# Edge phase: running maxima, edge weights and rescaled segment sums moved from SBUF staging buffers into PSUM

A Trainium2 kernel in raw Bass, reviewed for correctness before it was run.

## The reference

~~~python
import numpy as np
import jax
import jax.numpy as jnp
def _softmax(x, axis=-1):
    return jax.nn.softmax(x, axis=axis)
def _gelu(x):
    return jax.nn.gelu(x, approximate=True)
def _silu(x):
    return jax.nn.silu(x)
def _sigmoid(x):
    return jax.nn.sigmoid(x)
def _layernorm(x, axis=-1, eps=1e-05):
    m = jnp.mean(x, axis=axis, keepdims=True)
    v = jnp.var(x, axis=axis, keepdims=True)
    return (x - m) / jnp.sqrt(v + eps)
def _scatter_add(tgt, idx, src, axis=0):
    return tgt.at[idx].add(src)
def _segment_sum(src, seg, n):
    return jax.ops.segment_sum(src, seg, n)
kernel_name = 'mk_gps_d1_gnn_r8_c4d255'
def setup_inputs(seed: int=0):
    np.random.seed(seed)
    _w = jnp.asarray
    def _rec_inputs():
        import jax
        import jax.numpy as jnp
        _gk = jax.random.key(seed)
        x = -0.0003713 + 1 * jax.random.normal(jax.random.fold_in(_gk, 1), (6250, 256), jnp.float32)
        _s = jax.random.randint(jax.random.fold_in(_gk, 2), (100000,), 0, 6250, jnp.int32)
        _d = jax.random.randint(jax.random.fold_in(_gk, 3), (100000,), 0, 6250, jnp.int32)
        _loop = jnp.arange(6250, dtype=jnp.int32)
        src = jnp.concatenate([_s, _d, _loop])
        dst = jnp.concatenate([_d, _s, _loop])
        _o = jnp.argsort(dst, stable=True)
        src = src[_o]
        dst = dst[_o]
        edge_attr_16 = -0.00010739 + 0.99994 * jax.random.normal(jax.random.fold_in(_gk, 12), (206250, 16), jnp.float32)
        edge_attr_4 = jax.random.uniform(jax.random.fold_in(_gk, 13), (206250, 4), jnp.float32, 0.0, 1)
        return (x, src, dst, edge_attr_16, edge_attr_4)
    x, src, dst, edge_attr_16, edge_attr_4 = _rec_inputs()
    def _L0_gnn_setup():
        import jax, jax.numpy as jnp
        import numpy as np
        N = 6250
        E = 100000
        IN_DIM = 256
        H = 8
        D = 32
        T = 4
        F = 16
        NEG_SLOPE = 0.2
        key = jax.random.key(seed)
        ks = jax.random.split(key, 9)
        feat = jax.random.normal(ks[0], (N, IN_DIM), dtype=jnp.float32)
        e_pro = jax.random.normal(ks[1], (E, F), dtype=jnp.float32)
        mask = jax.random.uniform(ks[2], (E, T), dtype=jnp.float32)
        W_n = jax.random.normal(ks[3], (IN_DIM, H * D), dtype=jnp.float32) * (1.0 / np.sqrt(IN_DIM))
        attn_l = jax.random.normal(ks[4], (H, D, T), dtype=jnp.float32) * 0.1
        attn_r = jax.random.normal(ks[5], (H, D, T), dtype=jnp.float32) * 0.1
        attn_m = jax.random.normal(ks[6], (H, F, T), dtype=jnp.float32) * 0.1
        src = jax.random.randint(ks[7], (E,), 0, N, dtype=jnp.int32)
        dst = jax.random.randint(ks[8], (E,), 0, N, dtype=jnp.int32)
        return {'feat': feat, 'e_pro': e_pro, 'mask': mask, 'W_n': W_n, 'attn_l': attn_l, 'attn_r': attn_r, 'attn_m': attn_m, 'src': src, 'dst': dst}
    _L0_gnn_all = _L0_gnn_setup()
    _L0_gnn_in = {k: v for k, v in _L0_gnn_all.items() if k in ('W_n', 'attn_l', 'attn_r', 'attn_m')}
    del _L0_gnn_all
    def _L0_mix_setup():
        import jax, jax.numpy as jnp
        import numpy as np
        HEADS = 8
        DIM_HEAD = 32
        SCALE = DIM_HEAD ** (-0.5)
        EPS = 1e-05
        def _layernorm_gamma(x, gamma):
            mu = jnp.mean(x, axis=-1, keepdims=True)
            var = jnp.var(x, axis=-1, keepdims=True)
            return (x - mu) * jax.lax.rsqrt(var + EPS) * gamma
        key = jax.random.key(seed)
        k1, k2, k3 = jax.random.split(key, 3)
        B, N, D = (8, 2048, 256)
        hidden = HEADS * DIM_HEAD
        x = jax.random.normal(k1, (B, N, D), dtype=jnp.float32)
        Wqkv = jax.random.normal(k2, (D, 3 * hidden), dtype=jnp.float32) * D ** (-0.5)
        Wout = jax.random.normal(k3, (hidden, D), dtype=jnp.float32) * hidden ** (-0.5)
        gamma = jnp.ones((D,), dtype=jnp.float32)
        return {'x': x, 'Wqkv': Wqkv, 'Wout': Wout, 'gamma': gamma}
    _L0_mix_all = _L0_mix_setup()
    _L0_mix_in = {k: v for k, v in _L0_mix_all.items() if k in ('Wqkv', 'Wout', 'gamma')}
    del _L0_mix_all
    def _L0_ffn_setup():
        import jax, jax.numpy as jnp
        import numpy as np
        BN_EPS = 0.001
        def _bn(h, g, b, m, v):
            return g * (h - m) * jax.lax.rsqrt(v + BN_EPS) + b
        key = jax.random.key(seed)
        ks = jax.random.split(key, 8)
        B, F, Df = (256, 64, 256)
        E, H, D = (8, 256, 256)
        s1 = 1.0 / np.sqrt(Df)
        s2 = 1.0 / np.sqrt(H)
        return {'x': jax.random.normal(ks[0], (B, F, Df), jnp.float32), 'Wr': jax.random.normal(ks[1], (Df, E), jnp.float32) * s1, 'br': jnp.zeros((E,), jnp.float32), 'W1': jax.random.normal(ks[2], (E, Df, H), jnp.float32) * s1, 'b1': jnp.zeros((E, H), jnp.float32), 'g1': jnp.ones((E, H), jnp.float32), 'be1': jnp.zeros((E, H), jnp.float32), 'm1': jnp.zeros((E, H), jnp.float32), 'v1': jnp.ones((E, H), jnp.float32), 'W2': jax.random.normal(ks[3], (E, H, H), jnp.float32) * s2, 'b2': jnp.zeros((E, H), jnp.float32), 'g2': jnp.ones((E, H), jnp.float32), 'be2': jnp.zeros((E, H), jnp.float32), 'm2': jnp.zeros((E, H), jnp.float32), 'v2': jnp.ones((E, H), jnp.float32), 'Wo': jax.random.normal(ks[4], (E, H, D), jnp.float32) * s2, 'bo': jnp.zeros((E, D), jnp.float32)}
    _L0_ffn_all = _L0_ffn_setup()
    _L0_ffn_in = {k: v for k, v in _L0_ffn_all.items() if k in ('Wr', 'br', 'W1', 'b1', 'g1', 'be1', 'm1', 'v1', 'W2', 'b2', 'g2', 'be2', 'm2', 'v2', 'Wo', 'bo')}
    del _L0_ffn_all
    return {'x': x, 'src': src, 'dst': dst, 'edge_attr_16': edge_attr_16, 'edge_attr_4': edge_attr_4, 'L0_gnn_W_n': _L0_gnn_in['W_n'], 'L0_gnn_attn_l': _L0_gnn_in['attn_l'], 'L0_gnn_attn_r': _L0_gnn_in['attn_r'], 'L0_gnn_attn_m': _L0_gnn_in['attn_m'], 'L0_mix_Wqkv': _L0_mix_in['Wqkv'], 'L0_mix_Wout': _L0_mix_in['Wout'], 'L0_mix_gamma': _L0_mix_in['gamma'], 'L0_ffn_Wr': _L0_ffn_in['Wr'], 'L0_ffn_br': _L0_ffn_in['br'], 'L0_ffn_W1': _L0_ffn_in['W1'], 'L0_ffn_b1': _L0_ffn_in['b1'], 'L0_ffn_g1': _L0_ffn_in['g1'], 'L0_ffn_be1': _L0_ffn_in['be1'], 'L0_ffn_m1': _L0_ffn_in['m1'], 'L0_ffn_v1': _L0_ffn_in['v1'], 'L0_ffn_W2': _L0_ffn_in['W2'], 'L0_ffn_b2': _L0_ffn_in['b2'], 'L0_ffn_g2': _L0_ffn_in['g2'], 'L0_ffn_be2': _L0_ffn_in['be2'], 'L0_ffn_m2': _L0_ffn_in['m2'], 'L0_ffn_v2': _L0_ffn_in['v2'], 'L0_ffn_Wo': _L0_ffn_in['Wo'], 'L0_ffn_bo': _L0_ffn_in['bo']}
def reference(x, src, dst, edge_attr_16, edge_attr_4, L0_gnn_W_n, L0_gnn_attn_l, L0_gnn_attn_r, L0_gnn_attn_m, L0_mix_Wqkv, L0_mix_Wout, L0_mix_gamma, L0_ffn_Wr, L0_ffn_br, L0_ffn_W1, L0_ffn_b1, L0_ffn_g1, L0_ffn_be1, L0_ffn_m1, L0_ffn_v1, L0_ffn_W2, L0_ffn_b2, L0_ffn_g2, L0_ffn_be2, L0_ffn_m2, L0_ffn_v2, L0_ffn_Wo, L0_ffn_bo):
    import jax
    import jax.numpy as jnp
    def _L0_gnn_ref(feat, e_pro, mask, W_n, attn_l, attn_r, attn_m, src, dst):
        import jax, jax.numpy as jnp
        import numpy as np
        N = 6250
        E = 100000
        IN_DIM = 256
        H = 8
        D = 32
        T = 4
        F = 16
        NEG_SLOPE = 0.2
        feat_src = (feat @ W_n).reshape(N, H, D)
        el = jnp.einsum('nhd,hdt->nht', feat_src, attn_l)
        er = jnp.einsum('nhd,hdt->nht', feat_src, attn_r)
        em = jnp.einsum('ef,hft->eht', e_pro, attn_m)
        left = jnp.einsum('eht,et->eh', el[src], mask)
        right = jnp.einsum('eht,et->eh', er[dst], mask)
        em_e = jnp.einsum('eht,et->eh', em, mask)
        e = (left + right + em_e) / 3.0
        e = jnp.where(e > 0, e, NEG_SLOPE * e)
        e_max = jax.ops.segment_max(e, dst, num_segments=N)
        e_exp = jnp.exp(e - e_max[dst])
        e_sum = jax.ops.segment_sum(e_exp, dst, num_segments=N)
        a = e_exp / e_sum[dst]
        msg = feat_src[src] * a[:, :, None]
        rst = jax.ops.segment_sum(msg, dst, num_segments=N)
        return rst.reshape(N, H * D)
    def _L0_mix_ref(x, Wqkv, Wout, gamma):
        import jax, jax.numpy as jnp
        import numpy as np
        HEADS = 8
        DIM_HEAD = 32
        SCALE = DIM_HEAD ** (-0.5)
        EPS = 1e-05
        def _layernorm_gamma(x, gamma):
            mu = jnp.mean(x, axis=-1, keepdims=True)
            var = jnp.var(x, axis=-1, keepdims=True)
            return (x - mu) * jax.lax.rsqrt(var + EPS) * gamma
        B, N, D = x.shape
        qkv = x @ Wqkv
        q, k, v = jnp.split(qkv, 3, axis=-1)
        def to_heads(t):
            return t.reshape(B, N, HEADS, DIM_HEAD).transpose(0, 2, 1, 3)
        q, k, v = map(to_heads, (q, k, v))
        q = jax.nn.softmax(q, axis=-1) * SCALE
        k = jax.nn.softmax(k, axis=2)
        context = jnp.einsum('bhnd,bhne->bhde', k, v)
        out = jnp.einsum('bhde,bhnd->bhne', context, q)
        out = out.transpose(0, 2, 1, 3).reshape(B, N, HEADS * DIM_HEAD)
        out = out @ Wout
        return _layernorm_gamma(out, gamma)
    def _L0_ffn_ref(x, Wr, br, W1, b1, g1, be1, m1, v1, W2, b2, g2, be2, m2, v2, Wo, bo):
        import jax, jax.numpy as jnp
        import numpy as np
        BN_EPS = 0.001
        def _bn(h, g, b, m, v):
            return g * (h - m) * jax.lax.rsqrt(v + BN_EPS) + b
        feat = jnp.mean(x, axis=0)
        w = jax.nn.softmax(feat @ Wr + br, axis=-1)
        h = jnp.einsum('bfd,edh->bfeh', x, W1) + b1
        h = jax.nn.relu(_bn(h, g1, be1, m1, v1))
        h = jnp.einsum('bfeh,ehk->bfek', h, W2) + b2
        h = jax.nn.relu(_bn(h, g2, be2, m2, v2))
        y = jnp.einsum('bfeh,ehd->bfed', h, Wo) + bo
        return jnp.einsum('bfed,fe->bfd', y, w)
    xn = _layernorm(x, axis=-1)
    x = x + _L0_gnn_ref(xn, edge_attr_16, edge_attr_4, L0_gnn_W_n, L0_gnn_attn_l, L0_gnn_attn_r, L0_gnn_attn_m, src, dst) + _L0_mix_ref(xn[None], L0_mix_Wqkv, L0_mix_Wout, L0_mix_gamma)[0]
    x = x + _L0_ffn_ref(_layernorm(x, axis=-1)[None], L0_ffn_Wr, L0_ffn_br, L0_ffn_W1, L0_ffn_b1, L0_ffn_g1, L0_ffn_be1, L0_ffn_m1, L0_ffn_v1, L0_ffn_W2, L0_ffn_b2, L0_ffn_g2, L0_ffn_be2, L0_ffn_m2, L0_ffn_v2, L0_ffn_Wo, L0_ffn_bo)[0]
    return x
_drawn_inputs = setup_inputs
def setup_inputs(seed=0):
    import zlib
    import numpy as np
    out = dict(_drawn_inputs(seed))
    spreads = {'L0_mix_gamma': (1.0, 0.2),
     'L0_ffn_br': (0.0, 0.341),
     'L0_ffn_b1': (0.0, 0.407),
     'L0_ffn_g1': (1.0, 0.2),
     'L0_ffn_be1': (0.0, 0.422),
     'L0_ffn_m1': (0.0, 0.403),
     'L0_ffn_v1': (1.0, 0.6),
     'L0_ffn_b2': (0.0, 0.287),
     'L0_ffn_g2': (1.0, 0.2),
     'L0_ffn_be2': (0.0, 0.307),
     'L0_ffn_m2': (0.0, 0.296),
     'L0_ffn_v2': (1.0, 0.6),
     'L0_ffn_bo': (0.0, 0.1)}
    factors = {'edge_attr_16': 3.168,
     'edge_attr_4': 2.792,
     'L0_gnn_attn_r': 3.562,
     'L0_gnn_attn_m': 3.044}
    for name, (base, spread) in spreads.items():
        noise = np.random.default_rng([zlib.crc32(name.encode()), seed]).standard_normal(out[name].shape)
        drawn = base * np.exp(spread * noise) if base else spread * noise
        out[name] = jnp.asarray(drawn.astype(out[name].dtype))
    for name, factor in factors.items():
        out[name] = (out[name] * factor).astype(out[name].dtype)
    return out
~~~

## The kernel before

This version passed the check below.

Parts that the change does not touch are left out, as marked.

~~~python
from contextlib import ExitStack
import concourse.bass as bass
from concourse import mybir
F32 = mybir.dt.float32
BF16 = mybir.dt.bfloat16
I32 = mybir.dt.int32
U16 = mybir.dt.uint16
F32R = mybir.dt.float32r
ALU = mybir.AluOpType
ACT = mybir.ActivationFunctionType
AX_X = mybir.AxisListType.X
RMAX = bass.bass_isa.ReduceOp.max
P = 128
N = 6250
NT = -(-N // P)
NP = NT * P
LAST = N - (NT - 1) * P
D = 256
KD = D // P
H = 8
DH = D // H
T = 4
HT = H * T
F = 16
E = 206250
C = 8
GE = C * P
G = -(-E // GE)
EP = G * GE
PAD_DST = 8191
V = G + NT - 1
VK = -(-V // P)
VP = VK * P
ROW = D + HT
HW = DH + 1
SUMS = H * HW + H
SLOTS = 4
EARLY = 6
NEG = -1.0e30
SLOPE = 0.2
THIRD = 1.0 / 3.0
FIRST = 6
LN_EPS = 1e-5
BN_EPS = 1e-3
SCALE = DH ** -0.5
X = 8
EL = EP // P
class Kit:
    def __init__(self, nc, ctx):
        self.nc, self.ctx = nc, ctx
    def sb(self, name, shape, dt=F32):
        return self.ctx.enter_context(self.nc.sbuf_tensor(name, shape, dt))
    def ps(self, name, shape, dt=F32):
        return self.ctx.enter_context(self.nc.psum_tensor(name, shape, dt))
    def sem(self, name):
        return self.ctx.enter_context(self.nc.semaphore(name))
# ... lines 57 to 75 left out
def phase_nodes(nc, io, scr):
    with ExitStack() as ctx:
# ... lines 78 to 176 left out
        def _(sp):
            loads = [
# ... lines 179 to 181 left out
                (wout[:, :, :], io["Wout"].rearrange("(c p) n -> p c n", p=P)),
                (gamma[:, :], io["gamma"].rearrange("(a n) -> a n", a=1).broadcast_to([P, D])),
            ]
            for dst, src in loads:
                sp.dma_start(dst, src).then_inc(weights_in, 16)
            sp.wait_ge(zeroed, 1)
            for h in range(H):
                rows = slice(DH * (h % 4), DH * (h % 4) + DH)
                for side, name in enumerate(("attn_l", "attn_r")):
                    sp.dma_start(bd[rows, h // 4, HT * side + T * h:HT * side + T * h + T],
# ... lines 192 to 238 left out
        def _(act):
# ... lines 240 to 264 left out
            def exp_kq(t, s):
                act.wait_ge(ksub, t + 1)
                act.activation(kexp[:, s, :], kexp[:, s, :], ACT.Exp).then_inc(kexp_ok, 1)
                q = qtile[:, row_of(t), :].rearrange("p a n -> p (a n)")
                act.wait_ge(qsub, t + 1)
                act.activation(q, q, ACT.Exp).then_inc(qexp, 1)
            tiles(act, (exp_kq, 0))
            def turn_q(t, s):
# ... lines 273 to 281 left out
        def _(dve):
# ... lines 283 to 320 left out
            def shift(t, s):
# ... lines 322 to 328 left out
                dve.wait_ge(qmax_ok, t + 1)
                dve.tensor_tensor(q, q, qmax[:, s, :].unsqueeze(2).broadcast_to([P, H, DH]),
                                  ALU.subtract).then_inc(qsub, 1)
            def sum_q(t, s):
# ... lines 333 to 342 left out
            for c in range(KD):
                for j in range(4):
                    r = slice(DH * j, DH * j + DH)
                    dve.tensor_copy(ctx_sb[r, c, DH * j:DH * j + DH],
                                    ps_ft[c][r, P * c + DH * j:P * c + DH * j + DH]).then_inc(ctx_c, 1)
                dve.reciprocal(rsum[:, c:c + 1], ps_ft[c][:, D:D + 1]).then_inc(rsum_ok, 1)
            dve.wait_ge(ctxT_ps, 1)
# ... lines 350 to 355 left out
            def soften(t, s):
# ... lines 357 to 359 left out
                dve.tensor_tensor(qsm[:, s, :].rearrange("p (h d) -> p h d", h=H),
                                  qtile[:, row_of(t), :].rearrange("p a (h d) -> p (a h) d", h=H),
                                  qrs[:, row_of(t), :].rearrange("p a h -> p (a h)").unsqueeze(2)
                                  .broadcast_to([P, H, DH]), ALU.mult).then_inc(qsm_ok, 1)
            def measure_out(t, s):
                dve.wait_ge(out_mm, t + 1)
# ... lines 366 to 460 left out
def phase_edge_tables(nc, io, scr):
    with ExitStack() as ctx:
# ... lines 463 to 491 left out
        def _(sp):
            for dst, name in ((d_em, "dst_em"), (dn_em, "dst_next_em"), (d_lin, "dst_lin"), (dp_lin, "dst_prev_lin")):
                sp.dma_start(dst[:, :], io[name].rearrange("(p n) -> p n", p=P)).then_inc(loaded, 16)
            sp.dma_start(gf[:, :], io["group_first"].rearrange("(a n) -> a n", a=1).broadcast_to([P, G - 1])) \
                .then_inc(loaded, 16)
            sp.wait_ge(dm_ok, 1)
# ... lines 498 to 518 left out
        def _(dve):
# ... lines 520 to 523 left out
            dve.wait_ge(step, 1)
            dve.tensor_scalar(pen[:, :], same[:, :], NEG, None, ALU.mult).then_inc(pen_ok, 1)
            dve.tensor_single_scalar(gt[:, :], gf[:, :], 7, ALU.arith_shift_right).then_inc(step, 1)
            dve.wait_ge(iotas, 2)
# ... lines 528 to 533 left out
            dve.wait_ge(step, 4 + VK)
            dve.tensor_reduce(gt_f[:, 0, :], cmp[:, :, :], AX_X, ALU.add).then_inc(step, 1)
            dve.wait_ge(step, 5 + VK)
            dve.tensor_tensor(gt_f[:, 1, :], vf[:, :], gt_f[:, 0, :], ALU.subtract).then_inc(step, 1)
            dve.wait_ge(step, 6 + VK)
            dve.tensor_copy(gt_i[:, :, :], gt_f[:, :, :]).then_inc(visits_ok, 1)
def phase_edges(nc, io, scr):
    with ExitStack() as ctx:
        kit = Kit(nc, ctx)
        sb, ps, sem = kit.sb, kit.ps, kit.sem
        vg = sb("vg", [1, VP], I32)
        vt = sb("vt", [1, VP], I32)
        tvb = sb("tvb", [P, VP + 1])
        tbase = sb("tbase", [P, VP])
        nodeid = sb("nodeid", [P, VP])
        fresh = sb("fresh", [P, VP])
        pcol_i = sb("pcol_i", [P, 1], I32)
        pcol = sb("pcol", [P, 1])
        ident = sb("ident2", [P, P])
        bdm = sb("bdm", [C * F, C * HT])
        idx = sb("idx", [P, SLOTS, C], I32)
        a4 = sb("a4", [P, SLOTS, C * T])
        a16 = sb("a16", [C * F, SLOTS, P])
        dme = sb("dme", [P, SLOTS, C])
        d16r = sb("d16r", [P, SLOTS, GE], U16)
        penr = sb("penr", [H, SLOTS, GE + 1], BF16)
        er3 = sb("er3e", [P, SLOTS, 3 * HT], BF16)
        gat = sb("gat", [P, SLOTS, C, ROW])
        ohT = sb("ohT", [P, 2, GE], BF16)
        identb = sb("identb", [P, P], BF16)
        oh = sb("oh", [P, SLOTS, C, P])
        zm = sb("zm", [P, 2, C * HT])
        lg = sb("lg", [P, 2, C * H])
        e = sb("e", [P, 2, C * H])
        runf = sb("runf", [H, 2, GE])
        runm = sb("runm", [H, 2, GE])
        dlt = sb("dlt", [P, 2, C * H])
        msg = sb("msg", [P, 2, C, SUMS])
        acc = sb("acc", [P, 2, SUMS])
        absn = sb("absn", [P, 2, H])
        mm = sb("mm", [P, 2, 2, H])
        dd = sb("dd", [P, 2, 2, H])
        sc = sb("sc", [P, 2, 2, H])
        tmp = sb("tmp", [P, 2, H * HW])
        ps_z = [ps(f"ps_z{i}", [P, 512]) for i in range(2)]
        ps_e = ps("ps_e", [P, 1024])
        ps_m = ps("ps_m", [P, 512])
        ps_o = ps("ps_o", [P, C, P], BF16)
        ps_s = [ps(f"ps_s{i}", [P, 512]) for i in range(2)]
        tables_in = sem("g_tables_in")
        blocks_in = sem("g_blocks_in")
        pool_step = sem("g_pool_step")
        zeroed = sem("g_zeroed")
        pool_ok = sem("g_pool_ok")
        setup = sem("g_setup")
        setup_ok = sem("g_setup_ok")
        in_ = [sem(f"g_in{i}") for i in range(SLOTS)]
        gathered = [sem(f"g_gathered{i}") for i in range(SLOTS)]
        ohT_ok = sem("g_ohT_ok")
        oh_ps = sem("g_oh_ps")
        oh_ok = sem("g_oh_ok")
        z_mm = sem("g_z_mm")
        zm_ok = sem("g_zm_ok")
        lg_ok = sem("g_lg_ok")
        e_ok = sem("g_e_ok")
        eT_ps = sem("g_eT_ps")
        runf_ok = sem("g_runf_ok")
        runm_ok = sem("g_runm_ok")
        m_ps = sem("g_m_ps")
        dlt_ok = sem("g_dlt_ok")
        mend_ok = sem("g_mend_ok")
        p_ok = sem("g_p_ok")
        msg_ok = sem("g_msg_ok")
        sums = sem("g_sums")
        small = sem("g_small")
        dd_ok = sem("g_dd_ok")
        sc_ok = sem("g_sc_ok")
        max_ok = sem("g_max_ok")
        scaled = sem("g_scaled")
        acc_ok = sem("g_acc_ok")
        acc_out = [sem(f"g_acc_out{i}") for i in range(2)]
        LOADS = 7
        block = ctx.enter_context(nc.Block())
        def visits(eng, step):
            for v in range(FIRST):
                step(v, v % SLOTS)
            with eng.Fori(0, (V - FIRST) // SLOTS - 1) as k:
                for u in range(SLOTS):
                    step(k * SLOTS + (FIRST + u), (FIRST + u) % SLOTS)
            for v in range(V - SLOTS, V):
                step(v, v % SLOTS)
        @block.sync
        def _(sp):
            sp.dma_start(vg[:, :], scr["visit_group"].rearrange("(a n) -> a n", a=1)).then_inc(tables_in, 16)
            sp.dma_start(vt[:, :], scr["visit_tile"].rearrange("(a n) -> a n", a=1)).then_inc(tables_in, 16)
            sp.dma_start(tvb[:, 1:VP + 1], scr["visit_tile_f"].rearrange("(a n) -> a n", a=1)
                         .broadcast_to([P, VP])).then_inc(tables_in, 16)
            sp.wait_ge(zeroed, 1)
            for c in range(C):
                sp.dma_start(bdm[F * c:F * c + F, HT * c:HT * c + HT].rearrange("f (h t) -> f h t", h=H),
                             io["attn_m"].rearrange("h f t -> f h t")).then_inc(blocks_in, 16)
            sp.wait_ge(tables_in, 48)
            def loads(g, t, s, before):
                before()
                sp.dma_start(idx[:, s, :], io["src"][row_of(g), :, :].rearrange("a p c -> (a p) c")).then_inc(in_[s], 16)
                sp.dma_start(a4[:, s, :], io["a4"][row_of(g), :, :].rearrange("a p c -> (a p) c")).then_inc(in_[s], 16)
                sp.dma_start(a16[:, s, :], io["a16"][row_of(g), :, :].rearrange("a p c -> (a p) c")).then_inc(in_[s], 16)
                sp.dma_start(dme[:, s, :], scr["dm"][row_of(g), :, :].rearrange("a p c -> (a p) c")).then_inc(in_[s], 16)
                sp.dma_start(d16r[:, s, :], scr["dst16"].rearrange("(g n) -> g n", n=GE)[row_of(g), :]
                             .broadcast_to([P, GE])).then_inc(in_[s], 16)
                sp.dma_start(penr[:, s, :], scr["pen"][row_of(g * GE, GE + 1)].rearrange("(a n) -> a n", a=1)
                             .broadcast_to([H, GE + 1])).then_inc(in_[s], 16)
                sp.dma_start(er3[:, s, :], scr["er"][row_of(t), :, :].rearrange("a p c -> (a p) c")).then_inc(in_[s], 16)
            def store(t, v, before):
                before()
                sp.dma_start(scr["acc"][row_of(t), :, :].rearrange("a p c -> (a p) c"),
                             acc[:, v, :]).then_inc(acc_out[v], 16)
            def of_visit(table, v, most):
                return sp.value_load(table[0:1, row_of(v)], min_val=0, max_val=most)
# ... lines 653 to 677 left out
                    step(k * SLOTS + (FIRST + u), (FIRST + u) % SLOTS)
            for v in range(V - SLOTS - 2, V):
                t_now = of_visit(vt, v, NT - 1)
                sp.wait_ge(acc_ok, v + 1)
                sp.wait_ge(acc_out[(v + 1) % 2], 16 * ((v + 1) // 2))
                sp.dma_start(scr["acc"][row_of(t_now), :, :].rearrange("a p c -> (a p) c"),
                             acc[:, v % 2, :]).then_inc(acc_out[v % 2], 16)
            sp.wait_ge(acc_out[0], 16 * (V // 2))
            sp.wait_ge(acc_out[1], 16 * (V // 2))
        @block.gpsimd
        def _(pool):
            pool.memset(bdm[:, :], 0.0).then_inc(zeroed, 1)
            pool.memset(ident[:, :], 0.0).then_inc(pool_step, 1)
            pool.iota(pcol_i[:, :], pattern=[[0, 1]], base=0, channel_multiplier=1).then_inc(pool_ok, 1)
            pool.wait_ge(pool_step, 1)
            pool.affine_select(out=ident[:, :], in_=ident[:, :], compare_op=ALU.not_equal, fill=1.0,
                               base=0, pattern=[[-1, P]], channel_multiplier=1).then_inc(pool_ok, 1)
            pool.wait_ge(pool_ok, 2)
            pool.tensor_copy(identb[:, :], ident[:, :]).then_inc(pool_ok, 1)
            def gather(v, s):
                pool.wait_ge(in_[s], (v - s) * (4 * LOADS) + 16 * LOADS)
                pool.wait_ge(pool_ok, 3)
                settle(pool)
                for c in range(C):
                    pool.indirect_dma_start(
                        out=gat[:, s, c, :], out_offset=None, in_=scr["table_rows"],
                        in_offset=bass.IndirectOffsetOnAxis(ap=idx[:, s, c:c + 1], axis=0),
                    ).then_inc(gathered[s], 16)
            visits(pool, gather)
        @block.scalar
        def _(act):
            def weights(v, s):
                b = s % 2
                act.wait_ge(dlt_ok, v + 1)
                act.activation(msg[:, b, :, 0:H * HW].rearrange("p c (h w) -> p c h w", w=HW)[:, :, :, DH],
                               dlt[:, b, :].rearrange("p (c h) -> p c h", h=H), ACT.Exp,
                               scale=THIRD).then_inc(p_ok, 1)
            def one_hot(v, s):
                act.wait_ge(oh_ps, v + 1)
                if not (isinstance(v, int) and v < SLOTS):
                    act.wait_ge(sums, v - (SLOTS - 1))
                act.copy(oh[:, s, :, :], ps_o[:, 0:C, :]).then_inc(oh_ok, 1)
            def rescale(v, s):
                b, o = s % 2, (s + 1) % 2
                act.wait_ge(dd_ok, v + 1)
                act.activation(sc[:, b, :, :], dd[:, b, :, :], ACT.Exp, scale=THIRD).then_inc(sc_ok, 1)
                act.wait_ge(sc_ok, v + 1)
                for h in range(H):
                    cols = slice(h * HW, h * HW + HW)
                    act.mul(tmp[:, b, cols], ps_s[b][:, cols], sc[:, b, 1, h:h + 1]).then_inc(scaled, 1)
                    act.mul(acc[:, b, cols], acc[:, o, cols], sc[:, b, 0, h:h + 1]).then_inc(scaled, 1)
            one_hot(0, 0)
            def step(v, s):
                if not (isinstance(v, int) and v == V - 1):
                    one_hot(v + 1, (s + 1) % SLOTS)
                if not (isinstance(v, int) and v < 2):
                    rescale(v - 2, (s - 2) % SLOTS)
                weights(v, s)
            visits(act, step)
            rescale(V - 2, (V - 2) % SLOTS)
            rescale(V - 1, (V - 1) % SLOTS)
        @block.vector
        def _(dve):
            dve.memset(acc[:, :, :], 0.0).then_inc(setup, 1)
            dve.memset(tvb[:, 0:1], -1.0).then_inc(setup, 1)
            dve.wait_ge(pool_ok, 3)
            dve.wait_ge(tables_in, 48)
            dve.tensor_copy(pcol[:, :], pcol_i[:, :]).then_inc(setup, 1)
            dve.tensor_scalar(tbase[:, :], tvb[:, 1:VP + 1], float(P), None, ALU.mult).then_inc(setup, 1)
            dve.wait_ge(setup, 4)
            dve.tensor_scalar(nodeid[:, :], tbase[:, :], pcol[:, 0:1], None, ALU.add).then_inc(setup, 1)
            dve.tensor_tensor(fresh[:, :], tvb[:, 1:VP + 1], tvb[:, 0:VP], ALU.not_equal).then_inc(setup, 1)
            dve.wait_ge(setup, 6)
            dve.tensor_scalar(fresh[:, :], fresh[:, :], 2.0 * NEG, None, ALU.mult).then_inc(setup_ok, 1)
            dve.wait_ge(setup_ok, 1)
            def select(v, s):
                b = s % 2
                dve.wait_ge(in_[s], (v - s) * (4 * LOADS) + 16 * LOADS)
                if not (isinstance(v, int) and v < 2):
                    dve.wait_ge(oh_ps, v - 1)
                dve.tensor_scalar(ohT[:, b, :], d16r[:, s, :], nodeid[:, row_of(v)], None,
                                  ALU.is_equal).then_inc(ohT_ok, 1)
            select(0, 0)
            select(1, 1)
            def step(v, s):
# ... lines 763 to 766 left out
                assert ps_w == b
                mrg = ps_s[b][:, 0:H * HW].rearrange("p (h w) -> p h w", w=HW)
                dve.wait_ge(z_mm, v + 1)
                dve.tensor_tensor(
                    zm[:, b, :].rearrange("p (c h t) -> p c h t", c=C, h=H),
                    ps_z[b][:, 0:C * HT].rearrange("p (c h t) -> p c h t", c=C, h=H),
                    a4[:, s, :].rearrange("p (c t) -> p c t", c=C).unsqueeze(2).broadcast_to([P, C, H, T]),
                    ALU.mult).then_inc(zm_ok, 1)
                if merging:
                    dve.wait_ge(sums, w + 1)
                    dve.tensor_scalar(absn[:, b, :], mrg[:, :, DH], 0.5, NEG, ALU.is_lt,
                                      ALU.mult).then_inc(small, 1)
                    dve.tensor_scalar(mm[:, b, 0, :], acc[:, o, H * HW:SUMS], fresh[:, row_of(w)], None,
                                      ALU.add).then_inc(small, 1)
                dve.wait_ge(zm_ok, v + 1)
                dve.tensor_reduce(lg[:, b, :], zm[:, b, :].rearrange("p (q t) -> p q t", t=T),
                                  AX_X, ALU.add).then_inc(lg_ok, 1)
                if merging:
                    dve.wait_ge(small, w * 3 + 2)
                    dve.tensor_tensor(mm[:, b, 1, :], ps_s[b][:, H * HW:SUMS], absn[:, b, :],
                                      ALU.add).then_inc(small, 1)
                dve.wait_ge(lg_ok, v + 1)
                dve.scalar_tensor_tensor(e[:, b, :], lg[:, b, :], SLOPE, lg[:, b, :], ALU.mult,
                                         ALU.max).then_inc(e_ok, 1)
                if merging:
                    dve.wait_ge(small, w * 3 + 3)
                    if not (number and v < 4):
                        dve.wait_ge(acc_out[b], (w - b) * 8)
                    dve.tensor_tensor(acc[:, b, H * HW:SUMS], mm[:, b, 0, :], mm[:, b, 1, :],
                                      ALU.max).then_inc(max_ok, 1)
                if not (number and v == 0):
                    messages(v - 1, (s - 1) % SLOTS)
                if merging:
                    dve.wait_ge(max_ok, w + 1)
                    below_new_maximum(b)
                dve.wait_ge(eT_ps, v + 1)
                if not (number and v < 2):
                    dve.wait_ge(m_ps, v - 1)
                dve.tensor_tensor_scan(runf[:, b, :], penr[:, s, 0:GE], ps_e[0:H, 0:GE], NEG,
                                       ALU.add, ALU.max).then_inc(runf_ok, 1)
                dve.wait_ge(runf_ok, v + 1)
                dve.tensor_tensor_scan(runm[:, b, ::-1], penr[:, s, GE:0:-1], runf[:, b, ::-1], NEG,
                                       ALU.add, ALU.max).then_inc(runm_ok, 1)
                if not (number and v >= V - 2):
                    select(v + 2, (s + 2) % SLOTS)
                dve.wait_ge(m_ps, v + 1)
                if merging:
                    dve.wait_ge(sums, v - 1)
                dve.tensor_tensor(dlt[:, b, :], e[:, b, :], ps_m[:, 0:C * H], ALU.subtract).then_inc(dlt_ok, 1)
                dve.tensor_tensor(msg[:, b, :, H * HW:SUMS],
                                  ps_m[:, 0:C * H].rearrange("p (c h) -> p c h", c=C),
                                  dme[:, s, :].unsqueeze(2).broadcast_to([P, C, H]),
                                  ALU.mult).then_inc(mend_ok, 1)
                if merging:
                    join(w, s)
            def messages(v, s):
                dve.wait_ge(p_ok, v + 1)
                dve.wait_ge(gathered[s], (v - s) * (4 * C) + 16 * C)
                m4 = msg[:, s % 2, :, 0:H * HW].rearrange("p c (h w) -> p c h w", w=HW)
                dve.tensor_tensor(m4[:, :, :, 0:DH],
                                  gat[:, s, :, 0:D].rearrange("p c (h d) -> p c h d", h=H),
                                  m4[:, :, :, DH:HW].broadcast_to([P, C, H, DH]),
                                  ALU.mult).then_inc(msg_ok, 1)
            def below_new_maximum(b):
                dve.tensor_tensor(dd[:, b, :, :], mm[:, b, :, :],
                                  acc[:, b, H * HW:SUMS].unsqueeze(1).broadcast_to([P, 2, H]),
                                  ALU.subtract).then_inc(dd_ok, 1)
            def join(v, s):
                b = s % 2
                dve.wait_ge(scaled, v * (2 * H) + 2 * H)
                dve.tensor_tensor(acc[:, b, 0:H * HW], acc[:, b, 0:H * HW], tmp[:, b, :],
                                  ALU.add).then_inc(acc_ok, 1)
            def merge_alone(v, s):
                b, o = s % 2, (s + 1) % 2
                dve.wait_ge(sums, v + 1)
                dve.tensor_scalar(absn[:, b, :], ps_s[b][:, 0:H * HW].rearrange("p (h w) -> p h w", w=HW)[:, :, DH],
                                  0.5, NEG, ALU.is_lt, ALU.mult).then_inc(small, 1)
                dve.tensor_scalar(mm[:, b, 0, :], acc[:, o, H * HW:SUMS], fresh[:, row_of(v)], None,
                                  ALU.add).then_inc(small, 1)
                dve.wait_ge(small, v * 3 + 2)
                dve.tensor_tensor(mm[:, b, 1, :], ps_s[b][:, H * HW:SUMS], absn[:, b, :],
                                  ALU.add).then_inc(small, 1)
                dve.wait_ge(small, v * 3 + 3)
                dve.wait_ge(acc_out[b], (v - b) * 8)
                dve.tensor_tensor(acc[:, b, H * HW:SUMS], mm[:, b, 0, :], mm[:, b, 1, :], ALU.max).then_inc(max_ok, 1)
                dve.wait_ge(max_ok, v + 1)
                below_new_maximum(b)
                join(v, s)
            visits(dve, step)
            messages(V - 1, (V - 1) % SLOTS)
            merge_alone(V - 2, (V - 2) % SLOTS)
            merge_alone(V - 1, (V - 1) % SLOTS)
        @block.tensor
        def _(pe):
            pe.wait_ge(blocks_in, 16 * C)
            pe.wait_ge(pool_ok, 3)
            def edge_terms(v, s):
                b = s % 2
                pe.wait_ge(in_[s], (v - s) * (4 * LOADS) + 16 * LOADS)
                if not (isinstance(v, int) and v < 2):
                    pe.wait_ge(zm_ok, v - 1)
                pe.matmul(ps_z[b][:, 0:C * HT], a16[:, s, :], bdm[:, :], start=True, stop=False,
                          skip_group_check=True)
                pe.wait_ge(ohT_ok, v + 1)
                for c in range(C):
                    for part in range(3):
                        pe.matmul(ps_z[b][:, c * HT:(c + 1) * HT], ohT[:, b, c * P:(c + 1) * P],
                                  er3[:, s, part * HT:(part + 1) * HT], start=False,
                                  stop=False, skip_group_check=True)
                if not (isinstance(v, int) and v < 1):
                    pe.wait_ge(oh_ok, v)
                settle(pe)
                for c in range(C):
                    last = pe.transpose(ps_o[:, c, :], ohT[:, b, c * P:(c + 1) * P], identb[:, :])
                last.then_inc(oh_ps, 1)
            def source_terms(v, s):
                pe.wait_ge(gathered[s], (v - s) * (4 * C) + 16 * C)
                pe.matmul(ps_z[s % 2][:, 0:C * HT].rearrange("p (c n) -> p c n", c=C), ident[:, :],
                          gat[:, s, :, D:ROW], start=False, stop=True, skip_group_check=True).then_inc(z_mm, 1)
            def turn_logits(v, s):
                b = s % 2
                pe.wait_ge(e_ok, v + 1)
                if not (isinstance(v, int) and v < 1):
                    pe.wait_ge(runf_ok, v)
                for c in range(C):
                    last = pe.transpose(ps_e[0:H, c * P:(c + 1) * P], e[:, b, c * H:(c + 1) * H], ident[:, :])
                last.then_inc(eT_ps, 1)
            def turn_maxima(v, s):
                b = s % 2
                pe.wait_ge(runm_ok, v + 1)
                if not (isinstance(v, int) and v < 1):
                    pe.wait_ge(mend_ok, v)
                settle(pe)
                for c in range(C):
                    last = pe.transpose(ps_m[:, c * H:(c + 1) * H], runm[0:H, b, c * P:(c + 1) * P],
                                        ident[0:H, 0:H])
                last.then_inc(m_ps, 1)
            def segment_sums(v, s, chunks):
                b = s % 2
                if chunks[0] == 0:
                    pe.wait_ge(msg_ok, v + 1)
                    pe.wait_ge(mend_ok, v + 1)
                    pe.wait_ge(oh_ok, v + 1)
                    if not (isinstance(v, int) and v < 2):
                        pe.wait_ge(acc_ok, v - 1)
                for c in chunks:
                    last = pe.matmul(ps_s[b][:, 0:SUMS], oh[:, s, c, :], msg[:, b, c, :],
                                     start=(c == 0), stop=(c == C - 1), skip_group_check=True)
                if c == C - 1:
                    last.then_inc(sums, 1)
            edge_terms(0, 0)
            source_terms(0, 0)
            def step(v, s):
                more = not (isinstance(v, int) and v == V - 1)
                if more:
                    edge_terms(v + 1, (s + 1) % SLOTS)
                turn_logits(v, s)
                if not (isinstance(v, int) and v == 0):
                    segment_sums(v - 1, (s - 1) % SLOTS, range(0, EARLY))
                turn_maxima(v, s)
                if more:
                    source_terms(v + 1, (s + 1) % SLOTS)
                if not (isinstance(v, int) and v == 0):
                    segment_sums(v - 1, (s - 1) % SLOTS, range(EARLY, C))
            visits(pe, step)
            segment_sums(V - 1, (V - 1) % SLOTS, range(C))
def phase_ffn(nc, io, scr):
    B = 4
    NB = -(-NT // B)
    with ExitStack() as ctx:
        kit = Kit(nc, ctx)
        sb, ps, sem = kit.sb, kit.ps, kit.sem
        w_raw = sb("w_raw", [P, 2, 3, KD, D])
        w_lo = [sb(f"w_lo{i}", [P, X, KD, D], F32R) for i in range(3)]
        w_hi = [sb(f"w_hi{i}", [P, X, KD, D], F32R) for i in range(3)]
        wr = sb("wr", [P, KD, X])
        brb = sb("brb", [P, X])
        bo = sb("bo", [X, D])
        bn = sb("bn", [P, 10, X * KD])
        sc = sb("fsc", [P, 2, X * KD])
        sh = sb("fsh", [P, 2, X * KD])
        ident = sb("ident3", [P, P])
# ... lines 949 to 1025 left out
        FULL = NT // B
# ... lines 1027 to 1054 left out
        def _(sp):
            sp.dma_start(bn[:, :, :], io["bn"].rearrange("p (k n) -> p k n", k=10)).then_inc(bn_in, 16)
            sp.dma_start(wr[:, :, :], io["Wr"].rearrange("(c p) n -> p c n", p=P)).then_inc(weights_in, 16)
            sp.dma_start(brb[:, :], io["br"].rearrange("(a n) -> a n", a=1).broadcast_to([P, X])).then_inc(weights_in, 16)
            sp.dma_start(bo[:, :], io["bo"]).then_inc(weights_in, 16)
            def load(b, n):
                if not (isinstance(b, int) and b == 0):
                    sp.wait_ge(x2_ok, b)
                sp.dma_start(am[:, 0:n, :], scr["acc"][row_of(b * B, n), :, :].rearrange("a p c -> p a c")).then_inc(in_, 16)
                sp.dma_start(xm[:, 0:n, :], scr["xmix"][row_of(b * B, n), :, :].rearrange("a p c -> p a c")).then_inc(in_, 16)
            def load_weights(x):
# ... lines 1066 to 1104 left out
        def _(act):
            act.wait_ge(bn_in, 16)
            act.wait_ge(pool_ok, 3)
            for layer in range(2):
                act.activation(sc[:, layer, :], bn[:, 5 * layer + 4, :], ACT.Sqrt, bias=eps[:, 1:2]).then_inc(bn_sd, 1)
            act.wait_ge(bn_ok, 2)
            def prepare(b, s, n, x):
# ... lines 1112 to 1117 left out
                elif x == 5:
                    act.wait_ge(ls_ok, b + 1)
                    act.activation(lo[:, 0:n, :], lo[:, 0:n, :], ACT.Exp).then_inc(le_ok, 1)
            def relu(b, n, x, layer, hid, raw):
                for m in range(KD):
                    act.activation(hid[:, m, 0:n * P], ps_h[2 * layer + m][:, 0:n * P], ACT.Relu,
                                   bias=sh[:, layer, x * KD + m:x * KD + m + 1],
                                   scale=sc[:, layer, x * KD + m:x * KD + m + 1]).then_inc(raw, 1)
            def up(b, s, n, x):
                act.wait_ge(h1_ps, b * X + (x + 1))
# ... lines 1128 to 1137 left out
        def _(dve):
            dve.wait_ge(bn_sd, 2)
            dve.reciprocal(sc[:, :, :], sc[:, :, :]).then_inc(bn_step, 1)
            for layer in range(2):
                dve.tensor_tensor(sh[:, layer, :], bn[:, 5 * layer, :], bn[:, 5 * layer + 3, :],
                                  ALU.subtract).then_inc(bn_step, 1)
            dve.wait_ge(bn_step, 3)
            for layer in range(2):
                dve.tensor_tensor(sc[:, layer, :], sc[:, layer, :], bn[:, 5 * layer + 1, :], ALU.mult).then_inc(bn_step, 1)
            dve.wait_ge(bn_step, 5)
            dve.tensor_tensor(sh[:, :, :], sh[:, :, :], sc[:, :, :], ALU.mult).then_inc(bn_step, 1)
            dve.wait_ge(bn_step, 6)
            for layer in range(2):
# ... lines 1151 to 1160 left out
            def prepare(b, s, n, x):
                heads = am[:, 0:n, 0:H * HW].rearrange("p a (h w) -> p a h w", w=HW)
                if x == 0:
                    dve.wait_ge(in_, b * 32 + 32)
                    dve.tensor_scalar(rs[:, 0:n, :], heads[:, :, :, DH], 1e-30, None, ALU.max).then_inc(r0, 1)
                    dve.wait_ge(r0, b + 1)
                    dve.reciprocal(rs[:, 0:n, :], rs[:, 0:n, :]).then_inc(r1, 1)
                    dve.wait_ge(r1, b + 1)
                    for a in range(n):
                        dve.tensor_tensor(x2[:, s, a, :].rearrange("p (h d) -> p h d", h=H), heads[:, a, :, 0:DH],
                                          rs[:, a, :].unsqueeze(2).broadcast_to([P, H, DH]), ALU.mult).then_inc(v_ok, 1)
                    dve.wait_ge(v_ok, b * B + n)
                    dve.tensor_tensor(x2[:, s, 0:n, :], x2[:, s, 0:n, :], xm[:, 0:n, :], ALU.add).then_inc(x2_ok, 1)
# ... lines 1174 to 1191 left out
                elif x == 4:
                    dve.wait_ge(rt_ps, b + 1)
                    dve.tensor_tensor(lo[:, 0:n, :], ps_t[:, 0, 0:n * X].rearrange("p (a x) -> p a x", x=X),
                                      brb[:, :].unsqueeze(1).broadcast_to([P, n, X]), ALU.add).then_inc(lo_ok, 1)
                    dve.wait_ge(lo_ok, b + 1)
                    dve.tensor_reduce(lm[:, 0:n], lo[:, 0:n, :], AX_X, ALU.max).then_inc(lm_ok, 1)
                    dve.wait_ge(lm_ok, b + 1)
                    dve.tensor_tensor(lo[:, 0:n, :], lo[:, 0:n, :], lm[:, 0:n].unsqueeze(2).broadcast_to([P, n, X]),
                                      ALU.subtract).then_inc(ls_ok, 1)
                    split(xnT_hi[:, s, :, 0:n * P], xnT_lo[:, s, :, 0:n * P], xnT[:, :, 0:n * P], xnT_top, b + 1, xnT_parts)
                elif x == 5:
# ... lines 1203 to 1206 left out
                    dve.wait_ge(lrec_ok, b + 1)
                    dve.tensor_tensor(w[:, s, 0:n, :], lo[:, 0:n, :], lm[:, 0:n].unsqueeze(2).broadcast_to([P, n, X]),
                                      ALU.mult).then_inc(w_ok, 1)
                elif x == 6:
# ... lines 1211 to 1247 left out
        def _(pe):
# ... lines 1249 to 1281 left out
            def layer(done, src_hi, src_lo, i, x, n):
                for m in range(KD):
                    for k in range(KD):
                        cols = slice(m * P, (m + 1) * P)
                        last = in_parts(ps_h[2 * i + m][:, 0:n * P], w_hi[i][:, x, k, cols], w_lo[i][:, x, k, cols],
                                        src_hi[:, k, 0:n * P], src_lo[:, k, 0:n * P], k == 0, k == KD - 1)
                last.then_inc(done, 1)
# ... lines 1289 to 1318 left out
INPUTS = {
    "x": ((NT, P, D), F32), "W_n": ((D, D), F32), "W_nT": ((D, D), F32),
    "attn_l": ((H, DH, T), F32), "attn_r": ((H, DH, T), F32), "attn_m": ((H, F, T), F32),
    "Wqkv": ((D, 3 * D), F32), "Wout": ((D, D), F32), "gamma": ((D,), F32),
    "src": ((G, P, C), I32), "a4": ((G, P, C * T), F32), "a16": ((G, C * F, P), F32),
# ... lines 1324 to 1328 left out
SCRATCH = {
    "table": ((NT, P, ROW), F32), "er": ((NT, P, 3 * HT), BF16), "xmix": ((NT, P, D), F32),
    "dm": ((G, P, C), F32), "dst16": ((EP,), U16), "pen": ((EP + 1,), BF16),
    "visit_group": ((VP,), I32), "visit_tile": ((VP,), I32), "visit_tile_f": ((VP,), F32),
    "acc": ((NT, P, SUMS), F32),
}
def build(nc):
    io = {n: nc.dram_tensor(f"in_{n}", s, dt, kind="ExternalInput").ap() for n, (s, dt) in INPUTS.items()}
    io["out"] = nc.dram_tensor("out", (N, D), F32, kind="ExternalOutput").ap()
    scr = {n: nc.dram_tensor(f"scratch_{n}", s, dt).ap() for n, (s, dt) in SCRATCH.items()}
# ... lines 1339 to 1343 left out
def lay_out(i):
# ... lines 1345 to 1354 left out
    following[:-1] = dst[1:]
    following[GE - 1::GE] = -1
    before = np.full(EP, -1, dst.dtype)
    before[1:] = dst[:-1]
# ... lines 1359 to 1363 left out
    laid = {
# ... lines 1365 to 1368 left out
        "dst_em": edge_major(dst).reshape(-1), "dst_next_em": edge_major(following).reshape(-1),
        "dst_lin": dst, "dst_prev_lin": before, "group_first": dst[GE::GE], "bn": bn.reshape(P, 10 * X * KD),
    }
    for n in ("W_n", "attn_l", "attn_r", "attn_m"):
# ... lines 1373 to 1386 left out
~~~

## The change

The edge loop stops staging three intermediates in SBUF. The forward max scan runs in place in `ps_e` and the backward scan reads it there. ScalarE rescales the segment sums in place in `ps_s[b]`, so `runf` and `tmp` disappear. ScalarE also writes the edge weights into spare columns of the `ps_m` bank, so VectorE takes its broadcast operand from PSUM and can start the messages while the copy of the weights in `msg` is still being written.

~~~diff
--- before.py
+++ after.py
@@ -564,21 +564,20 @@
         oh = sb("oh", [P, SLOTS, C, P])
         zm = sb("zm", [P, 2, C * HT])
         lg = sb("lg", [P, 2, C * H])
         e = sb("e", [P, 2, C * H])
-        runf = sb("runf", [H, 2, GE])
         runm = sb("runm", [H, 2, GE])
         dlt = sb("dlt", [P, 2, C * H])
         msg = sb("msg", [P, 2, C, SUMS])
         acc = sb("acc", [P, 2, SUMS])
         absn = sb("absn", [P, 2, H])
         mm = sb("mm", [P, 2, 2, H])
         dd = sb("dd", [P, 2, 2, H])
         sc = sb("sc", [P, 2, 2, H])
-        tmp = sb("tmp", [P, 2, H * HW])
         ps_z = [ps(f"ps_z{i}", [P, 512]) for i in range(2)]
         ps_e = ps("ps_e", [P, 1024])
         ps_m = ps("ps_m", [P, 512])
+        ps_p = ps_m[:, 2 * C * H:3 * C * H].rearrange("p (c h) -> p c h", h=H)
         ps_o = ps("ps_o", [P, C, P], BF16)
         ps_s = [ps(f"ps_s{i}", [P, 512]) for i in range(2)]
         tables_in = sem("g_tables_in")
         blocks_in = sem("g_blocks_in")
@@ -602,8 +601,9 @@
         m_ps = sem("g_m_ps")
         dlt_ok = sem("g_dlt_ok")
         mend_ok = sem("g_mend_ok")
         p_ok = sem("g_p_ok")
+        pw_ok = sem("g_pw_ok")
         msg_ok = sem("g_msg_ok")
         sums = sem("g_sums")
         small = sem("g_small")
         dd_ok = sem("g_dd_ok")
@@ -708,8 +708,11 @@
         def _(act):
             def weights(v, s):
                 b = s % 2
                 act.wait_ge(dlt_ok, v + 1)
+                act.wait_ge(mend_ok, v + 1)
+                act.activation(ps_p, dlt[:, b, :].rearrange("p (c h) -> p c h", h=H), ACT.Exp,
+                               scale=THIRD).then_inc(pw_ok, 1)
                 act.activation(msg[:, b, :, 0:H * HW].rearrange("p c (h w) -> p c h w", w=HW)[:, :, :, DH],
                                dlt[:, b, :].rearrange("p (c h) -> p c h", h=H), ACT.Exp,
                                scale=THIRD).then_inc(p_ok, 1)
             def one_hot(v, s):
@@ -723,9 +726,9 @@
                 act.activation(sc[:, b, :, :], dd[:, b, :, :], ACT.Exp, scale=THIRD).then_inc(sc_ok, 1)
                 act.wait_ge(sc_ok, v + 1)
                 for h in range(H):
                     cols = slice(h * HW, h * HW + HW)
-                    act.mul(tmp[:, b, cols], ps_s[b][:, cols], sc[:, b, 1, h:h + 1]).then_inc(scaled, 1)
+                    act.mul(ps_s[b][:, cols], ps_s[b][:, cols], sc[:, b, 1, h:h + 1]).then_inc(scaled, 1)
                     act.mul(acc[:, b, cols], acc[:, o, cols], sc[:, b, 0, h:h + 1]).then_inc(scaled, 1)
             one_hot(0, 0)
             def step(v, s):
                 if not (isinstance(v, int) and v == V - 1):
@@ -801,12 +804,12 @@
                     below_new_maximum(b)
                 dve.wait_ge(eT_ps, v + 1)
                 if not (number and v < 2):
                     dve.wait_ge(m_ps, v - 1)
-                dve.tensor_tensor_scan(runf[:, b, :], penr[:, s, 0:GE], ps_e[0:H, 0:GE], NEG,
+                dve.tensor_tensor_scan(ps_e[0:H, 0:GE], penr[:, s, 0:GE], ps_e[0:H, 0:GE], NEG,
                                        ALU.add, ALU.max).then_inc(runf_ok, 1)
                 dve.wait_ge(runf_ok, v + 1)
-                dve.tensor_tensor_scan(runm[:, b, ::-1], penr[:, s, GE:0:-1], runf[:, b, ::-1], NEG,
+                dve.tensor_tensor_scan(runm[:, b, ::-1], penr[:, s, GE:0:-1], ps_e[0:H, GE - 1::-1], NEG,
                                        ALU.add, ALU.max).then_inc(runm_ok, 1)
                 if not (number and v >= V - 2):
                     select(v + 2, (s + 2) % SLOTS)
                 dve.wait_ge(m_ps, v + 1)
@@ -819,23 +822,23 @@
                                   ALU.mult).then_inc(mend_ok, 1)
                 if merging:
                     join(w, s)
             def messages(v, s):
-                dve.wait_ge(p_ok, v + 1)
+                dve.wait_ge(pw_ok, v + 1)
                 dve.wait_ge(gathered[s], (v - s) * (4 * C) + 16 * C)
                 m4 = msg[:, s % 2, :, 0:H * HW].rearrange("p c (h w) -> p c h w", w=HW)
                 dve.tensor_tensor(m4[:, :, :, 0:DH],
                                   gat[:, s, :, 0:D].rearrange("p c (h d) -> p c h d", h=H),
-                                  m4[:, :, :, DH:HW].broadcast_to([P, C, H, DH]),
+                                  ps_p.unsqueeze(3).broadcast_to([P, C, H, DH]),
                                   ALU.mult).then_inc(msg_ok, 1)
             def below_new_maximum(b):
                 dve.tensor_tensor(dd[:, b, :, :], mm[:, b, :, :],
                                   acc[:, b, H * HW:SUMS].unsqueeze(1).broadcast_to([P, 2, H]),
                                   ALU.subtract).then_inc(dd_ok, 1)
             def join(v, s):
                 b = s % 2
                 dve.wait_ge(scaled, v * (2 * H) + 2 * H)
-                dve.tensor_tensor(acc[:, b, 0:H * HW], acc[:, b, 0:H * HW], tmp[:, b, :],
+                dve.tensor_tensor(acc[:, b, 0:H * HW], acc[:, b, 0:H * HW], ps_s[b][:, 0:H * HW],
                                   ALU.add).then_inc(acc_ok, 1)
             def merge_alone(v, s):
                 b, o = s % 2, (s + 1) % 2
                 dve.wait_ge(sums, v + 1)
@@ -886,9 +889,9 @@
             def turn_logits(v, s):
                 b = s % 2
                 pe.wait_ge(e_ok, v + 1)
                 if not (isinstance(v, int) and v < 1):
-                    pe.wait_ge(runf_ok, v)
+                    pe.wait_ge(runm_ok, v)
                 for c in range(C):
                     last = pe.transpose(ps_e[0:H, c * P:(c + 1) * P], e[:, b, c * H:(c + 1) * H], ident[:, :])
                 last.then_inc(eT_ps, 1)
             def turn_maxima(v, s):
@@ -904,8 +907,9 @@
             def segment_sums(v, s, chunks):
                 b = s % 2
                 if chunks[0] == 0:
                     pe.wait_ge(msg_ok, v + 1)
+                    pe.wait_ge(p_ok, v + 1)
                     pe.wait_ge(mend_ok, v + 1)
                     pe.wait_ge(oh_ok, v + 1)
                     if not (isinstance(v, int) and v < 2):
                         pe.wait_ge(acc_ok, v - 1)
~~~

## The check

The check is the build for the chip, then a run in the instruction-level simulator with its race detector on. The run must end, and the outputs must be finite and agree with the reference within bounds. The ways it can end:

A. it passes
B. a data race: two accesses to the same memory (SBUF, PSUM or DRAM) that nothing orders, a PSUM bank conflict among them
C. a semaphore race: a wait that different increments can meet, or an increment or clear that is not ordered with a wait and can change what the wait sees
D. deadlock or hang: instructions wait on each other for ever, whether the build finds the cycle, the simulator stops, or the run times out
E. NaN or inf turns up in an output or on the way
F. wrong values: finite, but they differ from the reference by more than the check allows
G. a read of memory that was never written or still holds another tile's data, or an access out of bounds
H. the build refuses the kernel: no space, an operand or instruction that the hardware rules do not allow, or a check of the builder such as low-precision accumulation
I. the chip stops the program with an error

## The review, before the run

Space. The banks are `ps_z` 2, `ps_e` 2, `ps_m` 1, `ps_o` 1 (1024 bf16) and `ps_s` 2, which makes 8. `ps_p` is columns 128 to 191 of the 512 in `ps_m`, clear of the transposes in columns 0 to 63. SBUF use only shrinks, and one semaphore is added.

**`ps_m`/`ps_p`.** This bank now has three engines in it and only one copy, so it carries the most risk.
- PE to DVE: `m_ps`, as before.
- DVE to ACT: `dlt` and `mend` read columns 0 to 63. ACT's `wait_ge(mend_ok, v + 1)` keeps its write off the bank until both reads are done.
- ACT to DVE: `messages(v)` waits `pw_ok >= v + 1`.
- DVE to PE: in step v+1, PE runs `segment_sums(v, ...)` first, which waits `msg_ok >= v + 1`, and only then `turn_maxima(v + 1)`. The transposes cannot meet the read of `ps_p` or ACT's write.
- Reuse by ACT: `weights(v + 1)` needs `dlt_ok >= v + 2`. That follows `m_ps` of v+1 and so `msg_ok` of v.

**`msg`.** VectorE's write of columns 0:DH may now overlap in time with ScalarE's write of column DH. The bytes are disjoint (runs of 32 words, then one word, stride 33). The old version already left ScalarE's strided write unordered against the interleaved `mend` columns and passed, so interleaving alone is not reported.
- PE reads both halves and now has `wait_ge(p_ok, v + 1)` as well as `msg_ok`.
- For reuse at v+2, step v+2 waits `sums >= v + 1` before `dlt`, and ScalarE waits on `dlt_ok`.

**`dlt`.** The second exponential still reads it after `pw_ok`. The next write to that half is in step v+2, after `sums >= v + 1`. PE raises that only after `p_ok >= v + 1`, so the read is over.

**`ps_e`.** The first scan has identical input and output patterns, fp32, with one PSUM input and one SBUF input. That respects the PSUM page of the Trainium skill, which allows VectorE one PSUM tensor input.
- The backward scan waits `runf_ok`.
- PE's reuse wait was moved from `runf_ok` to `runm_ok >= v`, the last reader of visit v-1. Leaving it on `runf_ok` would have been a race.
- `GE - 1::-1` is 1023 down to 0, 1024 elements, the same as the old `::-1`.
- The output crosses two banks. The old scan already read both in one instruction.

**`ps_s`.** `absn` and `mm` read it before `dd_ok`, and ScalarE's in-place `mul` comes after `dd_ok`. `join` waits `v * 16 + 16` on `scaled`, and there are still 16 increments per visit.
- PE's next group in that bank is v+2, which waits `acc_ok >= v + 1`, that is `join(v)`. That wait now covers the PSUM read too.
- The `start=(c == 0)` matmul overwrites columns 0 to 271, so rescaled values do not leak into the next sums.

**Counts and cycles.** V = 202 + 49 - 1 = 250. Six visits, 60 trips of four and four visits make 250. `pw_ok` and `p_ok` each rise once per visit, from ScalarE only. ScalarE's new wait on `mend_ok` is satisfied before `join`, and `join` depends on `rescale(v - 2)`, which ScalarE issues before `weights(v)`. `runm_ok >= v` belongs to the previous VectorE step. No cycle appears. The tail `messages(V - 1)` and both `merge_alone` calls get their increments.

**Numerics and initialisation.** All PSUM copies are fp32, and the two exponentials have the same input and scale. `ps_p` is fully written before each read. ScalarE's writes do not depend on the written-bits, and no later matmul accumulates on those columns.

**Least trust.** The in-place two-bank scan and the reversed PSUM read deserve the least trust, because a builder rule could object to the form. No rule on the pages forbids fp32 writes there by VectorE. The interleaved writes into `msg` come second.

Chances: A 87%, B 5%, C 1%, D 1%, E 0.5%, F 2%, G 0.5%, H 2.5%, I 0.5%.

Forecast: A.

## The result

The version passed the check. It also gave the right result on a Trainium2 chip.

## An earlier try

An earlier version of this change failed with a data race:

~~~text
PsumBankConflict: PSUM bank conflict (core 0): Activation WRITE(ps_m) and the earlier DVE READ(ps_m) both use PSUM bank 4, partitions 0-31, and nothing orders them: the earlier instruction is DVE instruction #1072 and engine Activation is only synchronized with DVE instructions through #1071. Two engines may not access one 2048-byte PSUM bank within the same 32-partition quadrant at the same time, reads included and whether or not their bytes overlap (here partitions 0-127 on DVE and 0-127 on Activation): the bank is one single-ported RAM per partition and the hardware does not arbitrate. On trn2 the NEFF runs to completion and NRT reports TRAINIUM_NC_ERROR_TYPE_PSUM_COLLISION (NRT_EXEC_COMPLETED_WITH_ERR, code 1004), a colliding read can return corrupted data and a colliding Activation or DVE write is mostly dropped; measured for every pairing of a PE write, an Activation read or write and a DVE read or write in one block, clean across quadrants and across banks. Order the two with a semaphore wait, or put them on different banks. (neuron-cc's scheduler fences such pairs, in a pass concourse does not run; Tile serializes the accesses to each PSUM bank.)
[cut]
~~~

From that version to this one:

~~~diff
--- before.py
+++ after.py
@@ -703,20 +703,19 @@
                         out=gat[:, s, c, :], out_offset=None, in_=scr["table_rows"],
                         in_offset=bass.IndirectOffsetOnAxis(ap=idx[:, s, c:c + 1], axis=0),
                     ).then_inc(gathered[s], 16)
             visits(pool, gather)
         @block.scalar
         def _(act):
             def weights(v, s):
                 b = s % 2
                 act.wait_ge(dlt_ok, v + 1)
-                if not (isinstance(v, int) and v < 1):
-                    act.wait_ge(msg_ok, v)
+                act.wait_ge(mend_ok, v + 1)
                 act.activation(ps_p, dlt[:, b, :].rearrange("p (c h) -> p c h", h=H), ACT.Exp,
                                scale=THIRD).then_inc(pw_ok, 1)
                 act.activation(msg[:, b, :, 0:H * HW].rearrange("p c (h w) -> p c h w", w=HW)[:, :, :, DH],
                                dlt[:, b, :].rearrange("p (c h) -> p c h", h=H), ACT.Exp,
                                scale=THIRD).then_inc(p_ok, 1)
             def one_hot(v, s):
                 act.wait_ge(oh_ps, v + 1)
                 if not (isinstance(v, int) and v < SLOTS):
                     act.wait_ge(sums, v - (SLOTS - 1))
~~~

## Which parts matter

Each of these was run through the same check:

- the change without its part at lines 890 to 908 (from `pe.wait_ge(runf_ok, v)`) of the kernel before: failed with a data race ("RaceCondition: Single-core race (core 0) / READ(msg) without proper synchronization with prior op WRITE(msg) which is Activation instruction #496, but this READ is only synchronized with Activation instructions through #495. / Prior Instruction I-2745 : ACT Activation out=[dt.float32@msg_set+32:[[4352, 128], [272, 8], [33, 8]]] in=[dt.float32@dlt_set:[[128, 128], [1, 64]], 0, 0.3333333333333333, 0] func=ActivationFunctionType.Exp  update:S[g_p_ok]++1")

## Why

The change moves three intermediates into PSUM, so the waits around them now also have to keep engines apart in whole banks.

**`ps_m`, VectorE against ScalarE.** `ps_p` occupies columns 128 to 191. VectorE reads columns 0 to 63 twice, for `dlt` and then for `mend`. The columns are disjoint, but they share a bank. `act.wait_ge(mend_ok, v + 1)` keeps ScalarE out until the second read has ended.

The earlier try decides this place. Its only printed difference is `act.wait_ge(msg_ok, v)` where the `mend_ok` wait now stands, and it failed with "Activation WRITE(ps_m) and the earlier DVE READ(ps_m)". The report says ScalarE was synchronised only through #1071, while the read was #1072. That fits `dlt_ok` covering the subtraction and nothing covering the `mend` multiply issued directly after it.

The dropped `msg_ok` wait is not missed. `dlt` of visit v waits `m_ps >= v + 1`. PE raises that in `turn_maxima(v)`, after `segment_sums(v - 1, ...)` has waited `msg_ok >= v`. So the previous reader of `ps_p` has finished before ScalarE writes again.

**`ps_m`, PE.** In step v+1, `segment_sums(v, ...)` waits `msg_ok >= v + 1` before `turn_maxima(v + 1)` writes the bank. `messages(v)` had itself waited `pw_ok`, so ScalarE's write and VectorE's read are both over. The wait `runm_ok >= v + 2` inside `turn_maxima(v + 1)` gives the same order again, since VectorE issues `messages(v)` before the scans of visit v+1.

**`msg`.** Before the change, `messages` waited `p_ok`, so `msg_ok` covered ScalarE's column as well. It now waits `pw_ok`, and the second exponential may still be running when `msg_ok` rises. `pe.wait_ge(p_ok, v + 1)` restores the order for the matmuls.

The run without lines 890 to 908 decides this one. It reported READ(msg) unordered with a ScalarE write that updates `g_p_ok`, synchronised through #495 where #496 was needed. The two exponentials in `weights`, `pw_ok` first and `p_ok` second, match that gap of one. In the code only PE's matmuls still read `msg`.

**`ps_e`.** The backward scan waits `runf_ok >= v + 1`. PE's next transposes must follow that scan. They do so through `pe.wait_ge(runm_ok, v)`, and also through `turn_maxima(v - 1)`, which waits for the same value earlier in PE's order. The left-out part covered this wait too, but its report names only `msg`. By the code, the new wait repeats an order PE already has.

**`ps_s`.** VectorE's reads for `absn` and `mm` end before `dd_ok`, through the waits on `small`. ScalarE rescales in place after `dd_ok`. `join` waits for 16 increments of `scaled` per visit. PE refills the bank for visit v+2 only after `pe.wait_ge(acc_ok, v - 1)`, read at v+2 as `acc_ok >= v + 1`, which is `join(v)`. A slip that released the bank before `join` had read it would now lose sums (not run).

**Numbers.** Both exponentials use the same `dlt` and scale, and all the new PSUM data is fp32. The `start=(c == 0)` matmul overwrites every column of the old rescaled sums.

The evidence does not isolate the `runm_ok` wait, the in-place scan or the in-place rescale; no run shown changes one of them alone. Nothing shown says whether the change is faster.

## On a chip

The version also gave the right result on a Trainium2 chip, so the in-place two-bank scan and the reversed PSUM read hold there as well, at least for the run shown. Whether two accesses to one bank really collide depends on timing, so safety against collisions rests on the semaphore order in the code and on the race detector more than on one good run; how many chip runs were made is not shown.

## The review in hindsight

The forecast was right. The deciding step was to treat `ps_m` as one bank with three engines rather than as separate columns, and to find `act.wait_ge(mend_ok, v + 1)` between VectorE's second read and ScalarE's write. The earlier try failed at exactly that place. The review also saw that `msg_ok` alone no longer covers ScalarE's column of `msg`, and the run with a part left out confirmed that the `p_ok` wait is needed.

One statement is wrong: "Leaving it on `runf_ok` would have been a race." It assumed that the wait in `turn_logits` was PE's only order after the backward scan. `turn_maxima(v - 1)` comes earlier in PE's program and already executes `pe.wait_ge(runm_ok, v + 1)` with v-1, which is the same value. Walking PE's `step` in order for two visits would have shown that the moved wait is redundant. The forecast did not depend on it.

## What to carry to other kernels

When an intermediate moves into spare columns of a PSUM bank, list every access to that bank by every engine and check that something orders each pair from different engines: the Trainium skill's page "PSUM — Partial Sum Buffer" sets the guard by bank and quadrant, and the earlier try failed on disjoint columns of `ps_m`. A semaphore on a VectorE instruction covers that instruction and earlier VectorE ones, as the report counts them, not a second read issued right after it. When a consumer is moved to an earlier signal, find everyone who relied on the old wait through that consumer and give them their own wait, as PE needed `p_ok` here.
